# A change to a kernel

A Trainium2 kernel in raw Bass. Each change is traced through the code before it is run; then its result is given, and at the end why.

## The inputs

From the reference program:

~~~python
kernel_name = 'mk_xattn_ffn_d2_seqx_r4_b0ce83'
~~~

The reference program's inputs, by name, type and shape:

~~~text
x: float32 [16, 128, 256]
ctx_768: float32 [16, 128, 192]
L0_xattn_ln1_g: float32 [256]
L0_xattn_ln1_b: float32 [256]
L0_xattn_ln2_g: float32 [192]
L0_xattn_ln2_b: float32 [192]
L0_xattn_Wq: float32 [256, 256]
L0_xattn_bq: float32 [256]
L0_xattn_Wk: float32 [192, 256]
L0_xattn_bk: float32 [256]
L0_xattn_Wv: float32 [192, 256]
L0_xattn_bv: float32 [256]
L0_xattn_Wo: float32 [256, 256]
L0_xattn_bo: float32 [256]
L0_ffn_slot_init: float32 [64, 256]
L0_ffn_slot_scale: float32 [64, 1]
L0_ffn_w1: float32 [128, 512]
L0_ffn_b1: float32 [128]
L0_ffn_w2: float32 [64, 128]
L0_ffn_b2: float32 [64]
L0_ffn_gru_wih: float32 [768, 256]
L0_ffn_gru_whh: float32 [768, 256]
L0_ffn_gru_bih: float32 [768]
L0_ffn_gru_bhh: float32 [768]
L0_ffn_wv: float32 [256, 256]
L0_ffn_bv: float32 [256]
L0_ffn_wo: float32 [256, 256]
L0_ffn_bo: float32 [256]
L0_ffn_tau: float32 [1]
L1_xattn_Wq: float32 [256, 256]
L1_xattn_bq: float32 [256]
L1_xattn_Wk: float32 [192, 256]
L1_xattn_bk: float32 [256]
L1_xattn_Wv: float32 [192, 256]
L1_xattn_bv: float32 [256]
L1_xattn_W1: float32 [256, 512]
L1_xattn_b1: float32 [512]
L1_xattn_W2: float32 [512, 256]
L1_xattn_b2: float32 [256]
L1_ffn_gate_w: float32 [8, 256]
L1_ffn_w13_weight: float32 [8, 1024, 256]
L1_ffn_w2_weight: float32 [8, 256, 512]
~~~

## The kernel

This version passes the check below. Parts that the changes do not touch are left out, as marked.

~~~python
from contextlib import ExitStack
import numpy as np
import concourse.bass as bass
from concourse import mybir
F32 = mybir.dt.float32
ALU = mybir.AluOpType
ACT = mybir.ActivationFunctionType
AXX = mybir.AxisListType.X
P = 128
B, S, D = 16, 128, 256
DC = 192
KD = D // P
GB = 4
GT = GB * S
NG = B // GB
NSLOT, TOPK = 64, 8
NH, HD = 16, 16
HT8 = P // HD
HT4 = HT8 // 2
H1 = 2 * D
NE, INTER = 8, 512
NGRP, NPICK = 4, 2
ROW = D + NE
NT = B * S * NPICK // P + NE - 1
EB = 2 * GB
EARLY = -(-(EB * S * NPICK - NE * (P - 1)) // P)
LATE = NT - EARLY
FAR = 64 * P
DEEP, AHEAD = 4, 6
BIAS_FROM = 16
COUNT_AT = 13
LANE = 5 * 1024
EPS = 1e-5
NEG = -3.0e38
def columns(parts):
    at, out = 0, {}
    for name, n in parts:
        out[name] = (at, n)
        at += n
    return out, at
KEEP, KEEP_N = columns([
    ("ident", P), ("ones", P), ("head_mask", HT4),
    ("ln1_g", KD), ("ln1_b", KD), ("ln2_g", KD), ("ln2_b", KD), ("bq", KD), ("bv", KD),
    ("b1", 1), ("bih", 6), ("bhh", 6), ("fbv", KD), ("abq", KD), ("abk", KD), ("abv", KD), ("ab1", H1 // P), ("row_next", 1), ("hole_row", 1),
    ("w1", 4 * P), ("w2", NSLOT), ("wih", KD * 3 * D), ("aWq", KD * D), ("aWk", KD * D), ("aWv", KD * D),
    ("aW1", KD * H1), ("aW2", H1 // P * D), ("gate", KD * 32),
    ("above16", P // 2), ("ones16", P // 2), ("col_no", P), ("before_group", NGRP * NGRP), ("before_expert", NE * NE), ("tile_start", B), ("pick_start", NPICK * B), ("tile_no", NT), ("tile_first", NT), ("expert_no", NE),
])
KEEP_A, KEEP_B = KEEP["w1"][0], KEEP["wih"][0]
FOLD, FOLD_N = columns([
# ... lines 51 to 57 stand in the diff
def build(nc, x_d, ctx_d, ctxT_d, keep_d, fold_d, rows_d, w13_d, w2_d, xh_d, early_d, out_d):
    with ExitStack() as stack:
        def sb(name, shape, dt=F32):
            return stack.enter_context(nc.sbuf_tensor(name, shape, dt))
        def sem(name):
            return stack.enter_context(nc.semaphore(name))
        ps = stack.enter_context(nc.psum_tensor("ps", [P, 8, 512], F32))
        W13_N, W2_N = KD * 2 * INTER, INTER // P * D
        arena = sb("arena", [P, NG * LANE + 2 * 1024])
        w2e = arena[:, 0:NE * W2_N]
        W13 = [sb("w13_first", [P, W13_N])[:, :]] + [arena[:, at:at + W13_N] for at in (LANE + 3072, 2 * LANE + 3072, 2 * LANE)]
        assert NE * W2_N <= LANE + 3072 and W13_N <= 2048
        spare_yo = arena[:, 2 * LANE + 2048:2 * LANE + 3072]
        keep = sb("keep", [P, KEEP_N])
        rows = sb("rows", [P, ROWS_N])
        ring = sb("ring", [P, 6 * 1024])
        def kept(name, t=1):
            at, n = KEEP[name]
            v = keep[:, at:at + n]
            return v.rearrange("p (t n) -> p t n", t=t) if t > 1 else v
        def fold(name, t=KD):
            at, n = FOLD[name]
            return ring[:, at:at + n].rearrange("p (t n) -> p t n", t=t)
        def row(name):
            at, n = ROWS[name]
            return rows[:, at:at + n]
        assert FOLD_N <= 6 * 1024
        ident, ones = kept("ident"), kept("ones")
        qk = sb("qk", [P, KD, D])
        vo = sb("vo", [P, KD, D])
        q_col = sb("q_col", [P, KD])
        u_col = sb("u_col", [P, KD])
        w_col = sb("w_col", [P, KD])
        spread = sb("spread", [P, 2 * KD, P])
        slots = sb("slots", [P, KD, NSLOT])
        slot_mean = sb("slot_mean", [P, KD])
# ... lines 94 to 109 left out
        CH, Q = each(lambda g: split(part_of(g, 3), GB)), each(lambda g: split(part_of(g, 3 if g > 1 else 4), KD))
# ... lines 111 to 132 left out
        stat, mv, var = {}, {}, {}
        for g in range(NG):
            for m in ("x", "c"):
                stat[m, g], mv[m, g], var[m, g] = sb(f"stat_{m}{g}", [P, GB, 6]), sb(f"mv_{m}{g}", [P, GB, 2]), sb(f"var_{m}{g}", [P, GB])
        norms = ("xh", "ch", "xh2", "xh3", "xh4")
# ... lines 138 to 160 left out
        hot_tile = ring[:, 3584:3584 + PICKS * LATE].bitcast(BF16).rearrange("p (k v t) -> p k v t", k=PICKS, v=2)
        cmp1, cmp2 = (arena[:, NG * LANE + 1024 * h:NG * LANE + 1024 * (h + 1)] for h in range(2))
        routing = sb("routing", [P, 16 * P])
        spare = [routing[:, P * n:P * (n + 1)] for n in range(16)]
        PICK = NPICK * EB
        prob, masked, work, place = (spare[n].rearrange("p (b e) -> p b e", b=B) for n in (0, 1, 4, 5))
        which = routing[:, 2 * P:4 * P].rearrange("p (f k b e) -> p f k b e", f=B // EB, k=NPICK, b=EB)
        choice = routing[:, 6 * P:8 * P]
        picked = spare[8][:, 0:(EB + 1) * NE].bitcast(BF16).rearrange("p (f b e) -> p f b e", f=B // EB, b=EB + 1)
        g_top, r4, g_ok = (v[:, 0:B * NGRP].rearrange("p (b g) -> p b g", b=B) for v in spare[10:13])
        cols = spare[13]
        g_max, n_tiles, t_off, t_end, e_flt = cols[:, 0:B], cols[:, B:B + NE], cols[:, 24:32], cols[:, 32:40], cols[:, 40:40 + NT]
        full, f_end, left, n_left = (cols[:, n:n + NE] for n in range(80, 112, NE))
        used, f_off = tables[:, 0, :], tables[:, 1, :]
        rank_early, rank_late, col_early, col_late, tile_early, above, rest = (picks_at[:, n, :] for n in (0, 1, 2, 3, 4, 5, 12))
        limits = picks_at[:, 8:10, :].rearrange("p f n -> p (f n)")
        rest_tile, tile_at = (picks_at[:, n:n + 2, :].rearrange("p f n -> p (f n)") for n in (6, 10))
        w_sum = spare[14][:, 2 * B:3 * B]
        hole = spare[15][:, NT:NT + LATE]
        e_min = spare[15][:, 0:NT]
        scratch = arena[:, NG * LANE + 1536:NG * LANE + 2048]
        at_i = sb("at_i", [P, PICK], mybir.dt.int32)
        at_early = sb("at_early", [P, PICK], mybir.dt.int32)
        e_id = sb("e_id", [P, NT], mybir.dt.int32)
        blank = sb("blank", [P, ROW])
        tile_hot = sb("tile_hot", [P, NT, NE])
        row_no = sb("row_no", [P, NT], mybir.dt.int32)
        row_w = [sb(f"row_w{u}", [P, 1]) for u in range(DEEP)]
        row_w8 = [sb(f"row_w8{u}", [P, NE]) for u in range(DEEP)]
        at = KEEP["wih"][0]
        assert KEEP["aW2"][0] + KEEP["aW2"][1] - at >= DEEP * ROW + 2 * D + 2 * INTER
        XI = [keep[:, at + ROW * n:at + ROW * (n + 1)] for n in range(DEEP)]
        at += DEEP * ROW
        XIT = [keep[:, at + D * n:at + D * n + D].rearrange("p (k n) -> p k n", k=KD) for n in range(2)]
        at += 2 * D
        HA = [keep[:, at + INTER * n:at + INTER * n + INTER] for n in range(2)]
# ... lines 197 to 202 stand in the diff
        stored = [sem(f"stored{g}") for g in range(NG)]
        names = ("xh ch ch_pad xT_ps xT cT_ps cT q_ps q v_ps v s_ps nm p pT_ps pT o_ps "
                 "xh2 xT2_ps xT2 h_ps h lg_ps top ex al aT_ps aT ws_ps rw si_ps un gi_ps gi gr_ps gz_ps gn_ps ra rz rz_act n_pre n_act sn sv_ps sv fo_ps x2 "
                 "xh3 xb xT3_ps xT3 k_ps k v1_ps v1 v1_set q1_ps q1 f_ps f y_ps y xh4 xT4_ps xT4 gl_ps gl "
                 "kb sc_ps neg sub exp pt_ps pt ot_ps oq ot")
        names += "".join(f" var_{m} rs_{m}" for m in norms)
        s = {n: sem("s_" + n) for n in names.split()}
        fold_ps, fold_ok = sem("fold_ps"), sem("fold_ok")
        set_ok = sem("set_ok")
        blank_out, hot_ok, placed = sem("blank_out"), sem("hot_ok"), sem("placed")
        cols_known, cols_far, columns_ok = sem("cols_known"), sem("cols_far"), [sem(f"columns_ok{k}") for k in range(NPICK)]
        counts_read = sem("counts_read")
        pair_ok, pair_ps, pair_known, pair_sum, pair_added = (sem(t) for t in ("pair_ok", "pair_ps", "pair_known", "pair_sum", "pair_added"))
        w2_in, e_known = sem("w2_in"), sem("e_known")
        w13_in = [sem(f"w13_in{u}") for u in range(DEEP)]
        weights_ok, weights_in = sem("weights_ok"), sem("weights_in")
        g_diff, g_exp, picks, counted, routed = (sem(t) for t in ("g_diff", "g_exp", "picks", "counted", "routed"))
        xi_in = [sem(f"xi_in{u}") for u in range(DEEP)]
        xt_ps, xt, g_ps, u_ps, silu, act_ok, y_ps, y_ok, picked_ok, added = (
            sem("e_" + t) for t in ("xt_ps", "xt", "g_ps", "u_ps", "silu", "act_ok", "y_ps", "y_ok", "picked_ok", "added"))
        x_g = x_d.rearrange("(g b) p d -> g p b d", b=GB)
        c_g = ctx_d.rearrange("(g b) p d -> g p b d", b=GB)
        early_g = early_d[:, 0:D].rearrange("(g b p) d -> g p b d", b=GB, p=S)
        out_g, xh_g = (t.rearrange("(g b) p d -> g p b d", b=GB)
                       for t in (v[0:B * S, 0:D].rearrange("(b p) d -> b p d", b=B) for v in (out_d, xh_d)))
        UNITS, ALL = 2 * GB, 2 * B
        XT_PS, Y_PS = ps[:, 4, 0:D], [ps[:, 5 + u, 0:D] for u in range(2)]
        FIRST = EARLY + DEEP
        assert (NT - 2 - FIRST) % DEEP == 0
        def tiles_of(eng, step):
            for r in range(EARLY, FIRST):
                step(0, r)
            with eng.Fori(0, (NT - 2 - FIRST) // DEEP) as m:
                for r in range(FIRST, FIRST + DEEP):
                    step(m, r)
        def bank(k):
            return ps[:, k, :]
        ATTEND, FEED = 6, 7
        def scores_of(u):
            return ps[:, 2 * (u % 2):2 * (u % 2) + 2, :].rearrange("p t (h n) -> p (t h) n", h=4)
        def biased(u):
            return u % 2 == 0 or u >= BIAS_FROM
        def how_many(u, kind):
            return sum(biased(v) == kind for v in range(u + 1))
        def halves(k, n=2):
            return ps[:, k:k + n, :].rearrange("p t (h n) -> p (t h) n", h=2)
        ON_ACT = ((0, 1), (1, 0), (1, 1))
        def far_count(k, f):
            return ON_ACT.index((f, k)) + 1
        block = stack.enter_context(nc.Block(no_gpsimd_drain=True))
        @block.sync
        def _(sp):
            def rows_of(g):
                sp.dma_start(X[g], x_g[g]).then_inc(x_in[g], 16)
            def context_rows_of(g):
                sp.dma_start(CH[g][:, :, 0:DC], c_g[g]).then_inc(c_in[g], 16)
            def context_of(g):
                if g >= 2:
                    sp.wait_ge(s["v1_ps"], g - 1)
                sp.dma_start(YT[g % 2], ctxT_d[g]).then_inc(y_in[g], 16)
            def store(g):
                sp.wait_ge(s["xh4"], g + 1)
                sp.dma_start(out_g[g], X[g]).then_inc(stored[g], 16)
                sp.dma_start(xh_g[g], XH4[g]).then_inc(stored[g], 16)
                if g < EB // GB:
                    sp.dma_start(early_g[g], XH4[g]).then_inc(stored[g], 16)
            def some_keep(lo, hi, landed):
# ... lines 270 to 278 stand in the diff
            context_rows_of(1)
            some_fold(FOLD_B, FOLD_C, fold_in3)
            sp.dma_start(rows[:, :], rows_d.partition_broadcast(P)).then_inc(rows_in, 16)
            rows_of(2)
            context_rows_of(2)
            some_keep(KEEP_A, KEEP_B, keep_in2)
            some_fold(FOLD_C, FOLD_N, fold_in4)
            rows_of(3)
            context_rows_of(3)
            some_keep(KEEP_B, KEEP_N, keep_in3)
            for g in range(NG):
                context_of(g)
            sp.wait_ge(set_ok, 2)
            for n in range(2):
                sp.dma_start(out_d[B * S + n * P:B * S + n * P + P, :], blank[:, 0:D]).then_inc(blank_out, 16)
            sp.dma_start(xh_d[B * S:B * S + P, :], blank[:, :]).then_inc(blank_out, 16)
            store(0)
            store(1)
            sp.wait_ge(stored[0], 48)
            sp.wait_ge(stored[1], 48)
            sp.wait_ge(s["gl_ps"], 2)
            for n in range(NE):
                sp.dma_start(w2e[:, n * W2_N:(n + 1) * W2_N], w2_d[n]).then_inc(w2_in, 16)
            sp.wait_ge(weights_ok, 1)
            for normed_d in (early_d, xh_d):
                sp.dma_start(normed_d[0:EB * S, D:ROW].rearrange("(b p) e -> p b e", b=EB), prob[:, 0:EB]).then_inc(weights_in, 16)
            store(2)
            sp.wait_ge(e_known, 1)
            for t in range(NT):
                if t == 1:
                    sp.wait_ge(s["ot_ps"], 2 * UNITS)
                if t == 2:
                    sp.wait_ge(s["ot_ps"], 3 * UNITS)
                    sp.wait_ge(xi_in[1], 16)
                if t == 3:
                    sp.wait_ge(stored[2], 32)
                if t == EARLY:
                    sp.wait_ge(e_known, 2)
                if t >= DEEP:
                    sp.wait_ge(u_ps, t - DEEP + 1)
                e = sp.value_load(e_id[0:1, t:t + 1], min_val=0, max_val=NE - 1)
                sp.dma_start(W13[t % DEEP], w13_d[bass.ds(e, 1), :, :].rearrange("e p n -> (e p) n")).then_inc(w13_in[t % DEEP], 16)
            sp.wait_ge(added, 16 * NT)
        @block.gpsimd
        def _(pool):
            def root(g, name):
# ... lines 325 to 330 stand in the diff
                    pool.wait_ge(s["k"], g + 1)
                if u >= 2:
                    pool.wait_ge(s["sc_ps"], u - 1)
                pool.tensor_tensor(KB[u % 2], KT[g][:, t, bb * S:(bb + 1) * S].unsqueeze(1).broadcast_to([P, HT4, S]),
                                   kept("head_mask").unsqueeze(2).broadcast_to([P, HT4, S]), ALU.mult).then_inc(s["kb"], 1)
            def add_bias(g):
                if not g:
                    pool.wait_ge(rows_in, 16)
                pool.wait_ge(s["xh3"], g + 1)
                pool.tensor_tensor(X[g], X[g], row("ab2").unsqueeze(1).broadcast_to([P, GB, D]), ALU.add).then_inc(s["xb"], 1)
            def value_ones(g):
                pool.wait_ge(s["q1_ps"], g + 1)
                pool.memset(VS[g][:, :, :, HD:2 * HD], 1.0).then_inc(s["v1_set"], 1)
            def fetch(t):
                if not t:
                    pool.wait_ge(blank_out, 48)
                    for g in range(EB // GB):
                        pool.wait_ge(stored[g], 48)
                    pool.wait_ge(weights_in, 32)
                    pool.wait_ge(routed, 1)
                if t == EARLY:
                    for g in range(EB // GB, NG):
                        pool.wait_ge(stored[g], 32)
                    pool.wait_ge(weights_in, 48)
                    pool.wait_ge(routed, 2)
                if t >= DEEP:
                    pool.wait_ge(xt_ps, t - DEEP + 1)
                    pool.wait_ge(picked_ok, t - DEEP + 1)
                pool.indirect_dma_start(out=XI[t % DEEP], out_offset=None, in_=early_d if t < EARLY else xh_d,
                                        in_offset=bass.IndirectOffsetOnAxis(ap=row_no[:, t:t + 1], axis=0)).then_inc(xi_in[t % DEEP], 16)
            def add(t):
                pool.wait_ge(y_ok, t + 1)
                if t == NT - 2:
                    pool.wait_ge(pair_known, 1)
                if t == NT - 1:
                    pool.wait_ge(pair_added, 1)
                if t:
                    pool.wait_ge(added, 16 * min(t, NT - 2))
                rows_at = row_last[:, 0:1] if t == NT - 2 else row_no[:, t:t + 1]
                pool.indirect_dma_start(out=out_d, out_offset=bass.IndirectOffsetOnAxis(ap=rows_at, axis=0),
                                        in_=YO[t % DEEP], in_offset=None, compute_op=ALU.add).then_inc(added, 16)
            pool.memset(minus_half[:, :], -0.5).then_inc(set_ok, 1)
            pool.wait_ge(set_ok, 1)
            pool.memset(blank[:, :], 0.0).then_inc(set_ok, 1)
            for g in range(NG):
                pool.memset(CH[g][:, :, DC:DC + 1], 1.0)
                pool.memset(CH[g][:, :, DC + 1:D], 0.0).then_inc(s["ch_pad"], 1)
            root(0, "xh")
# ... lines 379 to 387 stand in the diff
            root(2, "xh2")
            root(3, "xh2")
            root(0, "xh3")
            spread_keys(0)
            value_ones(0)
            root(1, "xh3")
            root(2, "xh3")
            value_ones(1)
            value_ones(2)
            spread_keys(1)
            spread_keys(2)
            root(3, "xh3")
            spread_keys(3)
            add_bias(0)
            add_bias(1)
            spread_keys(4)
            add_bias(2)
            value_ones(3)
            spread_keys(5)
            spread_keys(6)
            spread_keys(7)
            spread_keys(8)
            spread_keys(9)
            spread_keys(10)
            spread_keys(11)
            spread_keys(12)
            spread_keys(13)
            spread_keys(14)
            root(0, "xh4")
            spread_keys(15)
            spread_keys(16)
            spread_keys(17)
            spread_keys(18)
            spread_keys(19)
            add_bias(3)
            spread_keys(20)
# ... lines 424 to 466 left out
        def _(act):
            def rows_turned(g):
                act.wait_ge(s["xT_ps"], g + 1)
                act.copy(xT[g], ps[:, 2 * g:2 * g + 2, :]).then_inc(s["xT"], 1)
            def context_turned(g):
                act.wait_ge(s["cT_ps"], g + 1)
                act.copy(CT[g], ps[:, 2 * g:2 * g + 2, :]).then_inc(s["cT"], 1)
# ... lines 474 to 476 left out
            def fold_query():
                act.wait_ge(fold_ps, 1)
                for m in range(KD):
                    act.activation(qk[:, m, :], ps[:, 4, m * D:(m + 1) * D], ACT.Copy, scale=kept("ln1_g")[:, m:m + 1])
            def query(g):
                if not g:
                    act.wait_ge(fold_ok, 2)
# ... lines 484 to 499 left out
            def rows2_turned(g):
                act.wait_ge(s["xT2_ps"], g + 1)
                act.copy(xT2[g], ps[:, 2 * g:2 * g + 2, :]).then_inc(s["xT2"], 1)
# ... lines 503 to 524 left out
            def rows3_turned(g):
                act.wait_ge(s["xT3_ps"], g + 1)
                act.copy(xT3[g], ps[:, 2 * g:2 * g + 2, :]).then_inc(s["xT3"], 1)
# ... lines 528 to 551 left out
            def probs1_turned(u):
# ... lines 553 to 555 left out
                act.copy(PQ[u % 2], ps[:, 4:6, :].rearrange("p t (h n) -> p (t h) n", h=4)).then_inc(s["pt"], 1)
# ... lines 557 to 561 left out
            def rows4_turned(g):
                act.wait_ge(s["xT4_ps"], g + 1)
                act.copy(xT4[g], ps[:, 4:6, :]).then_inc(s["xT4"], 1)
# ... lines 565 to 588 left out
            def gate(m, r):
                act.wait_ge(g_ps, DEEP * m + r + 1)
                act.activation(HA[r % 2], ps[:, 2 * (r % 2), :], ACT.Silu).then_inc(silu, 1)
# ... lines 592 to 604 left out
            act.wait_ge(keep_in, 16)
# ... lines 606 to 807 left out
        def _(pe):
            def mm(out, pairs):
                for k, (w, m) in enumerate(pairs):
                    ins = pe.matmul(out, w, m, start=(k == 0), stop=(k == len(pairs) - 1))
                return ins
# ... lines 813 to 819 left out
            def turn_x(g):
                pe.wait_ge(s["xh"], g + 1)
                if g >= 2:
                    pe.wait_ge(fold_ok, 4 if g == 2 else 7)
                turn_rows(XH[g], (2 * g, 2 * g + 1)).then_inc(s["xT_ps"], 1)
            def turn_context(g):
# ... lines 826 to 828 left out
                pe.wait_ge(s["ch"], g + 1)
                pe.wait_ge(s["ch_pad"], g + 1)
                turn_rows(CH[g], (2 * g, 2 * g + 1)).then_inc(s["cT_ps"], 1)
            def query(g):
                if not g:
                    pe.wait_ge(fold_ok, 1)
# ... lines 835 to 838 left out
                for h in range(KD):
                    ins = mm(bank(2 * g + h), [(qk[:, k, h * P:(h + 1) * P], xT[g][:, k, :]) for k in range(KD)])
                ins.then_inc(s["q_ps"], 1)
            def score(g):
                pe.wait_ge(s["q"], g + 1)
                if g < 2:
                    pe.wait_ge(s["cT"], g + 1)
                for t in range(GB):
                    tok = slice(t * S, (t + 1) * S)
                    ins = mm(bank(2 * g)[:, tok], [(Q[g][:, k, tok], CT[g][:, k, tok]) for k in range(KD)])
                ins.then_inc(s["s_ps"], 1)
            def value(g, half):
                if not g and not half:
                    pe.wait_ge(fold_ok, 4)
                if half:
                    pe.wait_ge(s["v"], 2 * g + 1)
                for t in (2 * half, 2 * half + 1):
                    ins = mm(halves(2 * g + 1, 1)[:, t % 2, :], [(CT[g][:, k, t * S:(t + 1) * S], vo[:, k, :]) for k in range(KD)])
# ... lines 857 to 862 left out
            def attend(g, half):
# ... lines 864 to 866 left out
                for t in (2 * half, 2 * half + 1):
                    ins = mm(halves(2 * g + 1 - half, 1)[:, t % 2, :], [(PT[g][:, t, :], V[g][:, t, :])])
# ... lines 869 to 872 left out
            def hidden(g):
                pe.wait_ge(s["xT2"], g + 1)
                mm(bank(2 * g), [(w1[:, k, :], xT2[g][:, k, :]) for k in range(KD)]).then_inc(s["h_ps"], 1)
            def logits(g):
                pe.wait_ge(s["h"], g + 1)
                for t in range(GB):
                    ins = mm(bank(2 * g + 1)[:, t * NSLOT:(t + 1) * NSLOT], [(HT[g][:, t * S:(t + 1) * S], kept("w2"))])
                ins.then_inc(s["lg_ps"], 1)
            def slot_inputs(g):
                pe.wait_ge(s["al"], g + 1)
                for h in range(2):
                    ins = mm(bank(2 * g + 1)[:, h:h + 1], [(AL[g][:, 2 * h:2 * h + 2, :].rearrange("p t n -> p (t n)"), ones[:, 0:1])])
# ... lines 885 to 900 left out
            def gate(g, at, o):
                for h in range(KD):
                    ins = mm(bank(o)[:, h * 256:(h + 1) * 256], [(kept("wih", KD)[:, k, (at + h) * P:(at + h + 1) * P], GI[g][:, k, :]) for k in range(KD)])
# ... lines 904 to 913 left out
            def slot_values(g):
                pe.wait_ge(s["sn"], g + 1)
                for h in range(2):
                    ins = mm(bank(2 * g)[:, h * D:(h + 1) * D], [(SN[g][:, k, h * P:(h + 1) * P], fvo[:, k, :]) for k in range(KD)])
# ... lines 918 to 927 left out
            def query1(g):
                pe.wait_ge(s["xT3"], g + 1)
                for h in range(KD):
                    ins = mm(bank(2 * g + h), [(kept("aWq", KD)[:, k, h * P:(h + 1) * P], xT3[g][:, k, :]) for k in range(KD)])
# ... lines 932 to 949 left out
            def score1(u):
# ... lines 951 to 956 left out
                for h in range(2):
                    own = slice(P // 2 * h, P // 2 * (h + 1))
                    ins = mm(bank(2 * t + h), [(Q1[g][own, t, bb * S:(bb + 1) * S], KB[t][own, :, :].rearrange("p h n -> p (h n)"))])
                ins.then_inc(s["sc_ps"], 1)
            def turn_probs1(u):
# ... lines 962 to 968 left out
                for h in range(HT8):
                    ins = turn(ps[:, 4 + h // 4, h % 4 * S:(h % 4 + 1) * S], PP[u % 2][:, h, :])
                ins.then_inc(s["pt_ps"], 1)
            def attend1(u):
# ... lines 973 to 979 left out
                for o in range(2):
                    for st in range(4):
                        at = (KD * o + t) * S
                        ins = mm(ps[32 * st:32 * st + 32, ATTEND, at:at + S], [(VS[g][:, b % GB, HT8 * t + 2 * st + o, :], PQ[t][:, 2 * st + o, :])])
                ins.then_inc(s["ot_ps"], 1)
            def hidden1(b):
# ... lines 986 to 992 left out
                for m in range(H1 // P):
                    ins = mm(bank(FEED)[:, m * S:(m + 1) * S], [(kept("aW1", KD)[:, k, m * P:(m + 1) * P], OT[b % 2][:, k, :]) for k in range(KD)])
                ins.then_inc(s["f_ps"], 1)
            def outputs1(b):
                pe.wait_ge(s["f"], b + 1)
                mm(bank(FEED)[:, 0:D], [(HF[b % 2][:, k, :], kept("aW2", H1 // P)[:, k, :]) for k in range(H1 // P)]).then_inc(s["y_ps"], 1)
# ... lines 999 to 1002 left out
            def gate_logits(g):
                pe.wait_ge(s["xT4"], g + 1 + g // (NG - 1))
                pe.wait_ge(s["y"], min(GB * g + 6, B))
                for k in range(KD):
                    for j in range(P // 32):
                        own = xT4[g][:, k, :].rearrange("p (t j n) -> p j t n", t=GB, n=32)[:, j]
                        ins = pe.matmul(ps[32 * j:32 * j + 32, FEED, 0:P], kept("gate", KD)[:, k, :], own, start=(k == 0), stop=(k == KD - 1))
# ... lines 1010 to 1051 left out
            def gate_up(m, r, halves=(0, 1)):
# ... lines 1053 to 1055 left out
                for g in halves:
                    for i in range(INTER // P):
                        at = [(2 * k + g) * INTER + i * P for k in range(KD)]
                        ins = mm(ps[:, 2 * (r % 2) + g, i * P:(i + 1) * P], [(W13[r % DEEP][:, at[k]:at[k] + P], XIT[r % 2][:, k, :]) for k in range(KD)])
                    ins.then_inc((g_ps, u_ps)[g], 1)
            def down(m, r):
                t = DEEP * m + r
                at = pe.value_load(e_id[0:1, bass.ds(t, 1)], min_val=0, max_val=NE - 1) * W2_N
                pe.wait_ge(act_ok, t + 1)
                if not r:
                    pe.wait_ge(w2_in, 16 * NE)
                if r == 1:
                    pe.wait_ge(s["oq"], B)
                if r >= 2:
                    pe.wait_ge(y_ok, t - 1)
                for k in range(INTER // P):
                    ins = pe.matmul(Y_PS[r % 2], HA[r % 2][:, k * P:(k + 1) * P], w2e[:, bass.ds(at + k * D, D)],
                                    start=(k == 0), stop=(k == INTER // P - 1))
                ins.then_inc(y_ps, 1)
            def step(m, r):
                turn_in(m, r + 2)
                gate_up(m, r + 1)
                down(m, r)
            def turn_pair():
                pe.wait_ge(pair_ok, 1)
                turn(bank(FEED)[:, 0:P], spread_rows).then_inc(pair_ps, 1)
            def same_sums():
                pe.wait_ge(pair_known, 1)
                pe.wait_ge(y_ok, NT - 1)
                mm(bank(FEED)[:, 0:D], [(same, YO[(NT - 2) % DEEP])]).then_inc(pair_sum, 1)
            def idle(n):
                for _ in range(n):
                    mm(bank(3)[:, 0:D], [(blank[:, 0:P], blank[:, 0:D])])
            w1 = kept("w1", 4)
            WqT, WkT, Wq, Wo, WvT, Wv = (fold(t) for t in ("WqT", "WkT", "Wq", "Wo", "WvT", "Wv"))
            def fold_query():
# ... lines 1092 to 1097 stand in the diff
                pe.wait_ge(fold_ok, 1)
# ... lines 1099 to 1110 stand in the diff
                    mm(ps[:, 4, m * D:(m + 1) * D], [(fold("fwv")[:, k, m * P:(m + 1) * P], fold("fwoT")[:, k, :]) for k in range(KD)])
            def fold_value_bias():
                pe.wait_ge(fold_ok, 3)
                mm(ps[:, 5, 0:D], [(spread[:, k, :], Wo[:, k, :]) for k in range(KD)]).then_inc(fold_ps, 1)
            def fold_slot_bias():
                pe.wait_ge(keep_in2, 16)
                pe.wait_ge(fold_ok, 4)
                mm(ps[:, 7, 0:1], [(w1[:, 2 + k, :], slot_mean[:, k:k + 1]) for k in range(KD)])
                mm(ps[:, 6, 0:D], [(spread[:, 2 + k, :], fold("fwoT")[:, k, :]) for k in range(KD)]).then_inc(fold_ps, 1)
            def fold_state():
                pe.wait_ge(fold_ok, 5)
                pe.wait_ge(fold_in4, 16)
                for m in range(6):
                    ins = mm(ps[:, 6, m * NSLOT:(m + 1) * NSLOT], [(fold("whh")[:, k, m * P:(m + 1) * P], slots[:, k, :]) for k in range(KD)])
                ins.then_inc(fold_ps, 1)
            def fold_feed_bias():
                pe.wait_ge(keep_in3, 16)
                for m in range(H1 // P):
                    ins = mm(ps[:, 7, m:m + 1], [(kept("aW1", KD)[:, k, m * P:(m + 1) * P], kept("abv")[:, k:k + 1]) for k in range(KD)])
# ... lines 1130 to 1147 stand in the diff
            turn_probs(0)
            fold_slot_bias()
            turn_x(2)
            score(1)
            value(0, 1)
            fold_state()
            attend(0, 0)
            value(1, 0)
            turn_context(2)
            attend(0, 1)
            value(1, 1)
            turn_probs(1)
            query(2)
            attend(1, 0)
            turn_x2(0)
            attend(1, 1)
            score(2)
            value(2, 0)
            fold_feed_bias()
            value(2, 1)
            turn_probs(2)
            hidden(0)
            attend(2, 0)
            attend(2, 1)
            turn_x(3)
            turn_x2(1)
            logits(0)
            turn_context(3)
            hidden(1)
            query(3)
            logits(1)
            turn_x2(2)
            score(3)
            slot_inputs(0)
            hidden(2)
            value(3, 0)
# ... lines 1184 to 1426 left out
        def _(dve):
            settle = dve.drain
            def gather_stats(g, name, scale=1.0, eps=EPS):
                m = "c" if name == "ch" else "x"
                settle()
                for t in range(GB):
                    dve.bn_aggr(mv[m, g][:, t, :], stat[m, g][:, t, :])
                settle()
                dve.tensor_scalar(var[m, g][:, :], mv[m, g][:, :, 1], scale, eps, ALU.mult, ALU.add).then_inc(s["var_" + name], 1)
            def norm(g, src, out, width, name):
                m = "c" if name == "ch" else "x"
                dve.wait_ge(s["rs_" + name], g + 1)
                for t in range(GB):
                    ins = dve.tensor_scalar(out[:, t, 0:width], src[:, t, 0:width], mv[m, g][:, t, 0:1], var[m, g][:, t:t + 1],
                                            ALU.subtract, ALU.mult)
# ... lines 1442 to 1447 left out
            def stats_c(g):
                dve.wait_ge(c_in[g], 16)
                for t in range(GB):
                    dve.bn_stats(stat["c", g][:, t, :], CH[g][:, t, 0:DC])
                gather_stats(g, "ch")
            def norm_x(g):
                norm(g, X[g], XH[g], D, "xh")
            def norm_c(g):
                norm(g, CH[g], CH[g], DC, "ch")
# ... lines 1457 to 1532 left out
            def new_slots(g):
                dve.wait_ge(s["n_act"], g + 1)
                for k in range(KD):
                    dve.tensor_tensor(per_batch(DF[g][:, k, :]), for_batches(slots[:, k, :]), per_batch(NN[g][:, k, :]), ALU.subtract)
# ... lines 1537 to 1550 left out
            def shift(u):
# ... lines 1552 to 1559 left out
                dve.tensor_tensor(PP[1], scores_of(u), mx[1][:, :].unsqueeze(2).broadcast_to([P, HT8, S]), ALU.subtract).then_inc(s["sub"], 1)
# ... lines 1561 to 1600 left out
            def route_shift(lo, hi):
# ... lines 1602 to 1604 left out
                dve.tensor_tensor(prob[:, lo:hi], gl[:, lo:hi], over(g_max, lo, hi), ALU.subtract).then_inc(g_diff, 1)
# ... lines 1606 to 1677 left out
            def early_places():
                settle()
                dve.tensor_tensor(tile_early, rank_early, col_early, ALU.subtract)
# ... lines 1681 to 1715 left out
            def leave_rest():
                settle()
                dve.tensor_scalar(above, above, -float(FAR), float(FAR), ALU.mult, ALU.add)
                dve.tensor_tensor(tile_early, tile_early, limits[:, 0:PICK], ALU.subtract)
                dve.tensor_tensor(left, left, used, ALU.subtract)
# ... lines 1721 to 1748 left out
            def late_tiles():
# ... lines 1750 to 1754 left out
                dve.tensor_tensor(rest_tile[:, PICK:2 * PICK], rank_late, col_late, ALU.subtract)
# ... lines 1756 to 1786 left out
            def match_rows():
                dve.wait_ge(pair_ps, 1)
                dve.tensor_scalar(same, bank(FEED)[:, 0:P], pair_rows[:, 0:1], None, ALU.is_equal)
                dve.scalar_tensor_tensor(pair_hit[:, 1:2], kept("hole_row"), P - 1.0, pair_rows[:, 0:1], ALU.add, ALU.subtract)
                settle()
                dve.tensor_reduce(pair_hit[:, 0:1], same, AXX, ALU.add)
                settle()
                dve.scalar_tensor_tensor(row_last[:, :], pair_hit[:, 1:2], pair_hit[:, 0:1], pair_rows[:, 0:1], ALU.mult, ALU.add).then_inc(pair_known, 1)
            def add_matched():
                dve.wait_ge(y_ok, NT)
                dve.wait_ge(pair_sum, 1)
                last = YO[(NT - 1) % DEEP]
                dve.tensor_tensor(last, last, bank(FEED)[:, 0:D], ALU.add).then_inc(pair_added, 1)
            def pick(m, r):
                t, u = DEEP * m + r, r % DEEP
                dve.wait_ge(xi_in[u], 16 * (m + r // DEEP + 1))
                dve.tensor_tensor(row_w8[u][:, :], tile_hot[:, bass.ds(t, 1), :].rearrange("p t e -> p (t e)"), XI[u][:, D:ROW], ALU.mult)
                settle()
                dve.tensor_reduce(row_w[u][:, :], row_w8[u][:, :], AXX, ALU.add).then_inc(picked_ok, 1)
            def gated(m, r):
                dve.wait_ge(silu, DEEP * m + r + 1)
                dve.wait_ge(u_ps, DEEP * m + r + 1)
                dve.tensor_tensor(HA[r % 2], HA[r % 2], ps[:, 2 * (r % 2) + 1, :], ALU.mult).then_inc(act_ok, 1)
            def step(m, r):
                pick(m, r + 2)
                gated(m, r + 1)
            def gate_logits(g):
                dve.wait_ge(s["gl_ps"], g + 1)
                dve.transpose(gl_all[:, g * GB:(g + 1) * GB, :].rearrange("p b e -> p (b e)"), bank(FEED)[:, 0:P]).then_inc(s["gl"], 1)
                settle()
            def folded():
                settle()
                dve.tensor_copy(mark[:, :], kept("bq")[:, 0:1]).then_inc(fold_ok, 1)
            def fold_query():
                dve.wait_ge(keep_in, 16)
                dve.wait_ge(fold_ps, 1)
# ... lines 1823 to 1829 stand in the diff
                dve.wait_ge(fold_ps, 3)
                dve.tensor_tensor(w_col[:, :], ps[:, 7, 8:8 + KD], kept("bv"), ALU.add)
                for m in range(KD):
                    dve.tensor_scalar(vo[:, m, :], ps[:, 6, m * D:(m + 1) * D], kept("ln2_g")[:, m:m + 1], None, ALU.mult)
                settle()
                for k in range(KD):
                    dve.tensor_scalar(spread[:, k, :], ones, w_col[:, k:k + 1], None, ALU.mult)
                folded()
            def fold_slots():
                dve.wait_ge(rows_in, 16)
                dve.wait_ge(fold_in3, 16)
                dve.tensor_tensor(slots[:, :, :], fold("slots"), row("slot_scale").unsqueeze(1).broadcast_to([P, KD, NSLOT]), ALU.mult)
                dve.tensor_scalar(inv_tau[:, :], row("tau"), -1.0, None, ALU.mult)
                dve.tensor_copy(b_rz[:, :], kept("bhh"))
                settle()
                dve.tensor_tensor(inv_tau[:, :], inv_tau[:, :], row("tau"), ALU.max)
                dve.tensor_reduce(slot_mean[:, :], slots[:, :, :], AXX, ALU.add)
                dve.tensor_tensor(b_rz[:, 0:4], b_rz[:, 0:4], kept("bih")[:, 0:4], ALU.add)
                settle()
                dve.tensor_scalar(inv_tau[:, :], inv_tau[:, :], 0.1, None, ALU.add)
                dve.tensor_scalar(slot_mean[:, :], slot_mean[:, :], 1.0 / NSLOT, None, ALU.mult)
                settle()
                dve.reciprocal(inv_tau[:, :], inv_tau[:, :])
            def fold_value_bias():
                dve.wait_ge(fold_ps, 4)
                ones_row = slice(DC - P, DC - P + 1)
                dve.tensor_tensor(vo[ones_row, 1, :], ps[ones_row, 5, 0:D], row("bo")[ones_row, :], ALU.add)
                dve.tensor_copy(fvo[:, :, :], split(ps[:, 4, :], KD))
                folded()
            def fold_slot_bias():
                dve.wait_ge(fold_ps, 5)
                dve.tensor_tensor(b1_col[:, :], ps[:, 7, 0:1], kept("b1"), ALU.add)
                dve.tensor_tensor(fvo_row[:, :], ps[:, 6, 0:D], row("fbo"), ALU.add)
                folded()
            def fold_state():
                dve.wait_ge(fold_ps, 6)
                dve.tensor_tensor(gh[:, :, :], ps[:, 6, 0:6 * NSLOT].rearrange("p (m n) -> p m n", m=6),
                                  b_rz[:, :].unsqueeze(2).broadcast_to([P, 6, NSLOT]), ALU.add)
                settle()
                dve.tensor_scalar(gh[:, 4:6, :], gh[:, 4:6, :], 0.5, None, ALU.mult)
                folded()
            def fold_feed_bias():
                dve.wait_ge(fold_ps, 7)
                dve.tensor_tensor(ab1_col[:, :], ps[:, 7, 0:H1 // P], kept("ab1"), ALU.add)
                folded()
            stats_x(0)
            fold_query()
            norm_x(0)
            stats_c(0)
            fold_query_bias()
            stats_x(1)
            norm_c(0)
            norm_x(1)
            fold_value()
            stats_c(1)
# ... lines 1885 to 1891 stand in the diff
            stats_c(3)
# ... lines 1893 to 1905 stand in the diff
            norm_x(3)
            gather_stats(1, "xh2")
            norm_x2(1)
            fold_feed_bias()
            add_attention(2, 0)
            add_attention(2, 1)
            top(0)
            gather_stats(2, "xh2")
            norm_x2(2)
            shares(0)
            top(1)
            share_sums(0)
            slot_inputs(0)
            most(3)
            shares(1)
            top(2)
            gate_r(0)
            gate_z(0)
            share_sums(1)
            slot_inputs(1)
            shares(2)
            candidate(0)
            add_attention(3, 0)
            new_slots(0)
            share_sums(2)
            add_attention(3, 1)
            gather_stats(3, "xh2")
            slot_inputs(2)
            slot_values(0)
            norm_x2(3)
            gate_r(1)
            gate_z(1)
            add_slots(0, 0)
            add_slots(0, 1)
            gather_stats(0, "xh3")
            candidate(1)
# ... lines 1942 to 2116 left out
    both = w.copy()
# ... lines 2118 to 2123 left out
def kernel(**inputs):
# ... lines 2125 to 2129 left out
    keep = packed(KEEP, KEEP_N, {
# ... lines 2131 to 2133 left out
        "aWq": tiles(L("Wq")), "aWk": twice(tiles(L("Wk"))), "aWv": twice(tiles(L("Wv"))), "aW1": tiles(L("W1")), "aW2": tiles(L("W2")),
# ... lines 2135 to 2143 left out
        "ln1_g": col(A("ln1_g")), "ln1_b": col(A("ln1_b")), "ln2_g": col(A("ln2_g")), "ln2_b": col(A("ln2_b")),
# ... lines 2145 to 2147 left out
    fold = packed(FOLD, FOLD_N, {
        "WqT": tiles(A("Wq").T), "WkT": tiles(wide(A("Wk").T, D)), "Wq": tiles(A("Wq")), "Wo": tiles(A("Wo")),
        "WvT": tiles(wide(A("Wv").T, D)), "Wv": tiles(A("Wv")), "whh": tiles(Fn("gru_whh").T),
        "fwv": tiles(Fn("wv")), "fwoT": tiles(Fn("wo").T), "slots": tiles(Fn("slot_init").T),
# ... lines 2152 to 2158 left out
    ctxT = twice(tiles(ctx.reshape(B * S, DC).T)).reshape(P, KD, NG, GT).transpose(2, 0, 1, 3)
# ... lines 2160 to 2174 left out
~~~

## The check

Each version is built for the chip and then run in the instruction-level simulator with its race detector on. The run must end, and the outputs must be finite and agree with the reference within bounds. A version can fail by a data race, a semaphore race, a deadlock, NaN or inf, wrong values, a read of memory that it has not written, or a refusal by the build. The simulator fills memory that was never written with NaN and refuses most reads of bytes that still belong to an earlier tile.

## Change 1, to the kernel above

~~~diff
--- before.py
+++ after.py
@@ -51,7 +51,7 @@
     ("WqT", KD * D), ("WkT", KD * D), ("Wq", KD * D), ("Wo", KD * D), ("WvT", KD * D), ("Wv", KD * D),
     ("fwv", KD * D), ("fwoT", KD * D), ("slots", KD * NSLOT), ("whh", KD * 3 * D),
 ])
-FOLD_A, FOLD_B, FOLD_C = FOLD["Wo"][0], FOLD["fwv"][0], FOLD["whh"][0]
+FOLD_U, FOLD_A, FOLD_B, FOLD_C = FOLD["Wq"][0], FOLD["Wo"][0], FOLD["fwv"][0], FOLD["whh"][0]
 ROWS, ROWS_N = columns([
     ("bo", D), ("slot_scale", NSLOT), ("b2", NSLOT), ("tau", 1), ("fbo", D), ("ab2", D),
 ])
@@ -197,6 +197,7 @@
         YO = [spare_yo[:, D * n:D * n + D] for n in range(DEEP)]
         keep_in, fold_in, rows_in = sem("keep_in"), sem("fold_in"), sem("rows_in")
         keep_in2, keep_in3, fold_in2, fold_in3, fold_in4 = (sem(t) for t in ("keep_in2", "keep_in3", "fold_in2", "fold_in3", "fold_in4"))
+        fold_in_u = sem("fold_in_u")
         x_in = [sem(f"x_in{g}") for g in range(NG)]
         c_in = [sem(f"c_in{g}") for g in range(NG)]
         y_in = [sem(f"y_in{g}") for g in range(NG)]
@@ -270,9 +271,10 @@
                 sp.dma_start(keep[:, lo:hi], keep_d[:, lo:hi]).then_inc(landed, 16)
             def some_fold(lo, hi, landed):
                 sp.dma_start(ring[:, lo:hi], fold_d[:, lo:hi]).then_inc(landed, 16)
-            some_fold(0, FOLD_A, fold_in)
+            some_fold(0, FOLD_U, fold_in)
+            rows_of(0)
             some_keep(0, KEEP_A, keep_in)
-            rows_of(0)
+            some_fold(FOLD_U, FOLD_A, fold_in_u)
             some_fold(FOLD_A, FOLD_B, fold_in2)
             context_rows_of(0)
             rows_of(1)
@@ -325,6 +327,12 @@
                 pool.wait_ge(s["var_" + name], g + 1)
                 v = var["c" if name == "ch" else "x", g]
                 pool.tensor_tensor(v[:, :], v[:, :], minus_half[:, :], ALU.pow).then_inc(s["rs_" + name], 1)
+            def norm_c(g):
+                pool.wait_ge(s["rs_ch"], g + 1)
+                for t in range(GB):
+                    ins = pool.tensor_scalar(CH[g][:, t, 0:DC], CH[g][:, t, 0:DC], mv["c", g][:, t, 0:1], var["c", g][:, t:t + 1],
+                                             ALU.subtract, ALU.mult)
+                ins.then_inc(s["ch"], 1)
             def spread_keys(u):
                 g, bb, t = u // UNITS, u // 2 % GB, u % 2
                 if u % UNITS == 0:
@@ -379,9 +387,12 @@
             root(0, "ch")
             root(1, "xh")
             root(1, "ch")
+            norm_c(1)
             root(2, "xh")
             root(2, "ch")
+            norm_c(2)
             root(3, "ch")
+            norm_c(3)
             root(0, "xh2")
             root(3, "xh")
             root(1, "xh2")
@@ -1092,6 +1103,10 @@
                 pe.wait_ge(fold_in, 16)
                 for m in range(KD):
                     mm(ps[:, 4, m * D:(m + 1) * D], [(WqT[:, k, m * P:(m + 1) * P], WkT[:, k, :]) for k in range(KD)])
+            def fold_query_row():
+                pe.wait_ge(keep_in, 16)
+                pe.wait_ge(fold_in_u, 16)
+                for m in range(KD):
                     ins = mm(ps[:, 5, m:m + 1], [(Wq[:, k, m * P:(m + 1) * P], kept("ln1_b")[:, k:k + 1]) for k in range(KD)])
                 ins.then_inc(fold_ps, 1)
             def fold_query_bias():
@@ -1099,12 +1114,12 @@
                 for m in range(KD):
                     ins = mm(ps[:, 7, m:m + 1], [(WkT[:, k, m * P:(m + 1) * P], u_col[:, k:k + 1]) for k in range(KD)])
                 ins.then_inc(fold_ps, 1)
-            def fold_value():
+            def fold_value(m):
                 pe.wait_ge(fold_in2, 16)
-                for m in range(KD):
-                    mm(ps[:, 6, m * D:(m + 1) * D], [(WvT[:, k, m * P:(m + 1) * P], Wo[:, k, :]) for k in range(KD)])
-                    ins = mm(ps[:, 7, 8 + m:9 + m], [(Wv[:, k, m * P:(m + 1) * P], kept("ln2_b")[:, k:k + 1]) for k in range(KD)])
-                ins.then_inc(fold_ps, 1)
+                mm(ps[:, 6, m * D:(m + 1) * D], [(WvT[:, k, m * P:(m + 1) * P], Wo[:, k, :]) for k in range(KD)])
+                ins = mm(ps[:, 7, 8 + m:9 + m], [(Wv[:, k, m * P:(m + 1) * P], kept("ln2_b")[:, k:k + 1]) for k in range(KD)])
+                if m:
+                    ins.then_inc(fold_ps, 1)
             def fold_slot_values():
                 pe.wait_ge(fold_in3, 16)
                 for m in range(KD):
@@ -1130,18 +1145,20 @@
                 ins.then_inc(fold_ps, 1)
             pe.wait_ge(set_ok, 2)
             idle(4)
-            pe.wait_ge(keep_in, 16)
             fold_query()
-            fold_value()
             idle(1)
+            fold_query_row()
+            idle(2)
+            fold_value(0)
             turn_x(0)
             fold_query_bias()
             query(0)
-            fold_slot_values()
+            fold_value(1)
             turn_context(0)
             turn_x(1)
+            fold_slot_values()
+            score(0)
             fold_value_bias()
-            score(0)
             query(1)
             value(0, 0)
             turn_context(1)
@@ -1823,7 +1840,7 @@
                 dve.tensor_tensor(u_col[:, :], ps[:, 5, 0:KD], kept("bq"), ALU.add)
                 folded()
             def fold_query_bias():
-                dve.wait_ge(fold_ps, 3)
+                dve.wait_ge(fold_ps, 2)
                 dve.tensor_tensor(q_col[:, :], ps[:, 7, 0:KD], kept("ln2_g"), ALU.mult)
                 folded()
             def fold_value():
@@ -1885,7 +1902,6 @@
             fold_slots()
             most(0)
             fold_value_bias()
-            norm_c(1)
             stats_x(2)
             stats_c(2)
             norm_x(2)
@@ -1893,13 +1909,11 @@
             fold_slot_bias()
             most(1)
             stats_x(3)
-            norm_c(2)
             add_attention(0, 0)
             add_attention(0, 1)
             gather_stats(0, "xh2")
             fold_state()
             norm_x2(0)
-            norm_c(3)
             add_attention(1, 0)
             most(2)
             add_attention(1, 1)
~~~

### Trace

1. The diff, hunk by hunk.
- `FOLD_U` = start of `Wq`. Widths give WqT 0, WkT 512, Wq 1024, Wo 1536.
- New semaphore `fold_in_u`.
- sync: the fold DMA 0:1536 becomes 0:1024 on `fold_in`, then x rows 0, keep on `keep_in`, then 1024:1536 on `fold_in_u`.
- gpsimd: a new `norm_c(g)` writes `CH[g][:, t, 0:DC]` and increments `s["ch"]`. It is called for g = 1, 2, 3.
- PE: `fold_query` is split. `fold_query_row` writes bank 5 and increments `fold_ps`.
- PE: `fold_value(m)` writes half of bank 6 and column 8+m of bank 7, and increments only at m=1.
- PE order: `fold_value(1)` moves after `query(0)`, `fold_slot_values` after `turn_x(1)`, and `score(0)` before `fold_value_bias`.
- DVE: `fold_query_bias` waits for `fold_ps` 2 instead of 3, and three `norm_c` calls go.

2. Does every PE read of `ring` and `keep` still have its DMA wait? `fold_query` reads WqT and WkT, columns 0:1024, after `pe.wait_ge(fold_in, 16)`. `fold_query_row` reads Wq and `ln1_b` after `keep_in` and `fold_in_u`. `fold_value` reads Wo, WvT and Wv (from 1536) after `fold_in2`. The removed early `keep_in` wait reappears before the first use of `ident` in `turn_x(0)`. The idle matmuls read `blank`, covered by `set_ok` 2. These reads are all covered.

3. Does `fold_ps` count correctly? PE now increments: row 1, query bias 2, `fold_value(1)` 3, value bias 4, slot bias 5, state 6, feed bias 7. DVE waits: `fold_query` 1, `fold_query_bias` 2, `fold_value` 3, `fold_value_bias` 4, then 5, 6, 7. All increments come from PE in program order, and matmuls complete in that order. The old wait of 3 would have been legal too, but later. No count is ambiguous.

4. Can this cycle? PE's query bias waits for `fold_ok` 1, from DVE's `fold_query`, which waits for `fold_ps` 1. `turn_x(0)` waits for `norm_x(0)`, which follows on DVE. DVE's bias then needs 2, already issued. `turn_context(0)` and `turn_x(1)` need `norm_c(0)` and `norm_x(1)`, both before DVE `fold_value`. That one needs 3, issued before those turns. `score(0)` needs Q from ACT, which waits for `fold_ok` 2. DVE `most(0)` precedes its `fold_value_bias`, and PE issues score and then value bias after `fold_ok` 3. The printed waits form no cycle.

5. Pool `norm_c(1)`: is its input ready? DVE `gather_stats` drains after the `bn_aggr` writes and then increments `var_ch` on the variance instruction. `root(1, "ch")` waits for `var_ch` 2 and writes `var`. `norm_c` then has `pool.wait_ge(s["rs_ch"], g + 1)`, which orders that Pool write before the scalar read. The `c_in` arrival and the `bn_stats` reads are transitively before. Operands are SBUF, with `[P,1]` pointer scalars of one dtype, and no PSUM is involved. The pad memset touches columns DC:D, disjoint from 0:DC.

6. Two engines now increment `s["ch"]`. Could Pool's increment satisfy the wait for g = 0? DVE runs `norm_c(0)`, then `stats_c(1)` with two drains, then `var_ch` 2. Pool's first increment requires `var_ch` 2 through `root(1, "ch")`. So DVE's increment comes first, and later ones are Pool's own, in order 2, 3, 4. Each is on the last of four `tensor_scalar` instructions; each Q7 core serves its own partitions in order. The count keeps its meaning.

7. Bank 4: `fold_slot_values` overwrites what ACT's `fold_query` reads. It stayed behind `query(0)`, which consumes `qk`; part of that function's waits are in left-out lines. The move only makes it later. Bank 5 is next written by `fold_value_bias` after `fold_ok` 3, later than DVE's bank 5 read. DVE copies bank 4 after `fold_ps` 4, after both writers.

8. Bank 7: PE `fold_query_bias` writes `ps[:, 7, m:m + 1]`, columns 0 and 1, and raises `fold_ps` to 2. DVE may then run `dve.tensor_tensor(q_col[:, :], ps[:, 7, 0:KD], kept("ln2_g"), ALU.mult)`. PE continues with `query(0)` and `fold_value(1)`. The latter writes `ps[:, 7, 8 + m:9 + m]` with m = 1, column 9 of the same bank, in all four quadrants.

9. Does anything hold `fold_value(1)` until DVE's read is over? Its only wait is `fold_in2` 16, already met by `fold_value(0)`. `query(0)` shows `pe.wait_ge(fold_ok, 1)`, whereas the read's completion is `fold_ok` 2. The ACT-side `act.wait_ge(fold_ok, 2)` gates the Q output, which PE first reads at `score(0)`, later. `turn_x(0)` waits for `norm_x(0)`, earlier on DVE than the read. Lines 835 to 838 are left out; an `xT` wait there would lead only to ACT's copy, not to DVE's read. On the printed lines the write and the read are unordered.

10. Did the old order have this? Old `fold_value` wrote columns 8 and 9 before the query bias, and the next bank 7 write, in `fold_slot_bias`, waits for `fold_ok` 4. So the conflict is new. Bytes are disjoint: columns 0:2 are bytes 0 to 7, column 9 bytes 36 to 39. The Trainium skill's PSUM page says a TensorE write and a VectorE read on one bank × quadrant collide even at disjoint columns, and asks for guarding by bank. The surrounding code alternates whole banks (`halves(2 * g + 1 - half, 1)`, `Y_PS`), which fits bank guarding.

11. Would the values suffer otherwise? `start=True` clears only written bits, so columns 0:2 and the first half of bank 6 keep their data. DVE `fold_value` reads banks 6 and 7 after 3, when both halves are complete. The arithmetic is unchanged.

12. Weighing: data waits, counts, the Pool normalization and ordering hold. The one fault is the unordered bank 7 pair: PE `fold_value(1)` against the DVE `q_col` read. A checker that tracks ordering by bank should report it whatever the timing; one that compares only bytes would let it through. The forecast is a PSUM bank race.

Verdict before the run: it fails with a data race (chance of passing: 27 in 100).

### Result

The version failed with a data race.

~~~text
PsumBankConflict: PSUM bank conflict (core 0): PE WRITE(ps) and the earlier DVE READ(ps) both use PSUM bank 7, partitions 0-31, and nothing orders them: the earlier instruction is DVE instruction #25 and engine PE is only synchronized with DVE instructions through #15.
Prior Instruction I-5142 : DVE TensorTensor wait:S[fold_ps]>=2 out=[dt.float32@q_col_set:[[2, 128], [1, 2]]] in=[dt.float32@ps_set+3584:[[4096, 128], [1, 2]], dt.float32@keep_set+264:[[6529, 128], [1, 2]]] op=AluOpType.mult 
Current Instruction I-2149 :  PE Matmult out=[dt.float32@ps_set+3593:[[4096, 128], [1, 1]]] in=[dt.float32@keep_set+266:[[6529, 128], [1, 1]], dt.float32@ring_set+2688:[[6144, 128], [1, 128]]] start_tensor_calc=True stop_tensor_calc=False tile_size=(128, 128) tile_position=(0, 0) 
~~~

## Trying a fix

Steps 8 and 9 found this. DVE #25 is the `q_col` multiply reading bank 7; the PE Matmult is `fold_value(1)` writing column 9, ordered only behind DVE #15. The write needs `fold_ok` 2, placed there because `fold_value(0)` precedes the read's own input.

~~~diff
--- before.py
+++ after.py
@@ -1117,4 +1117,6 @@
             def fold_value(m):
                 pe.wait_ge(fold_in2, 16)
+                if m:
+                    pe.wait_ge(fold_ok, 2)
                 mm(ps[:, 6, m * D:(m + 1) * D], [(WvT[:, k, m * P:(m + 1) * P], Wo[:, k, :]) for k in range(KD)])
                 ins = mm(ps[:, 7, 8 + m:9 + m], [(Wv[:, k, m * P:(m + 1) * P], kept("ln2_b")[:, k:k + 1]) for k in range(KD)])
~~~

`folded()` drains DVE after the `q_col` read and raises `fold_ok` to 2, so `fold_value(1)` starts behind that read. DVE needs only `fold_ps` 2 to get there, already issued by PE, so no cycle forms. No count changes, and the fold functions' later bank 7 writes wait for `fold_ok` 4 and 5. The remaining risk is a hidden second fault, in the Pool normalization or in left-out waits around banks 0 and 4; the printed orders look sound. Chance of passing: 86 in 100.

The patched version passed the check.

The run confirms that the wait removes the bank 7 conflict and that nothing deadlocks; the patched version was not run on a chip. The patch cures the fault. "DVE needs only `fold_ps` 2" is false: `norm_x(0)` also waits for `rs_xh`, and `stats_c(0)` for `c_in[0]`. The patch gives up the overlap of `fold_value(1)` with `stats_c(0)` and the `q_col` multiply; `norm_x(0)` was already ahead of it, through `turn_x(0)`. Placed between its two `mm` calls, the wait would leave the bank 6 group free.

## Why change 1 failed

The rule is per bank and quadrant, as the Trainium skill's PSUM page states, so disjoint columns do not help. In the original kernel both halves of `fold_value` ran before PE `fold_query_bias`, so PE's queue order and DVE's wait for `fold_ps` put both writes before the read.

A chip would be harmed if the two accesses overlap: the skill gives a collision error and mostly wrong data for the colliding read. Whether they overlap here is not run.

The trace in hindsight. The forecast before the run was right. Steps 8, 9 and 10 decided it and hold: column 9 is written, nothing printed orders it after the read, and the conflict goes by bank. Steps 7 and 9 leaned on left-out lines of PE `query`; the message settles it for step 9, since PE had synchronized with DVE only through #15. It says nothing of ACT's read of bank 4 in step 7, for which the pass of the patched version, with the same order there, is the evidence. The doubt in step 12 about a bytes-only checker is settled too. The pass of the patched version supports steps 4 to 6 in the simulator. The trace named no second fault, and none appeared.

To carry over. When a matmul group is split or moved past another engine's read of the same PSUM bank and quadrant, check that waits still order the write and the read, one way or the other, even if the columns differ.
